# A change to a kernel

A Trainium2 kernel in raw Bass. Each change is traced through the code before it is run; then its result is given, and at the end why.

## The inputs

From the reference program:

~~~python
kernel_name = 'mk_sandwich_d2_jaxref_r8_7ec8b8'
~~~

The reference program's inputs, by name, type and shape:

~~~text
L0_attn_x: float32 [16, 256, 128]
L0_attn_in_proj_w: float32 [128, 512]
L0_attn_conv_w: float32 [256, 4]
L0_attn_conv_b: float32 [256]
L0_attn_x_proj_w: float32 [256, 40]
L0_attn_dt_proj_w: float32 [8, 256]
L0_attn_dt_proj_b: float32 [256]
L0_attn_A_log: float32 [256, 16]
L0_attn_D_param: float32 [256]
L0_attn_out_proj_w: float32 [256, 128]
L0_ffn_wq: float32 [128, 128]
L0_ffn_bq: float32 [128]
L0_ffn_wk: float32 [128, 128]
L0_ffn_bk: float32 [128]
L0_ffn_wv: float32 [128, 128]
L0_ffn_bv: float32 [128]
L0_ffn_wo: float32 [128, 128]
L0_ffn_bo: float32 [128]
L0_ffn_ln1_g: float32 [128]
L0_ffn_ln1_b: float32 [128]
L0_ffn_ln2_g: float32 [128]
L0_ffn_ln2_b: float32 [128]
L0_ffn_wr: float32 [128, 8]
L0_ffn_w1: float32 [8, 128, 512]
L0_ffn_b1: float32 [8, 512]
L0_ffn_w2: float32 [8, 512, 128]
L0_ffn_b2: float32 [8, 128]
L1_attn_W_qkv: float32 [128, 384]
L1_attn_b_qkv: float32 [384]
L1_attn_W_out: float32 [128, 128]
L1_attn_b_out: float32 [128]
L1_ffn_wqkv: float32 [2, 128, 1536]
L1_ffn_q_scale: float32 [2, 64]
L1_ffn_k_scale: float32 [2, 64]
L1_ffn_wo: float32 [2, 512, 128]
L1_ffn_ln_g: float32 [2, 128]
L1_ffn_ln_b: float32 [2, 128]
L1_ffn_w1: float32 [2, 128, 682]
L1_ffn_b1: float32 [2, 682]
L1_ffn_w2: float32 [2, 341, 128]
L1_ffn_b2: float32 [2, 128]
~~~

## The kernel

This version passes the check below. Parts that the changes do not touch are left out, as marked.

~~~python
from contextlib import ExitStack
import numpy as np
import concourse.bass as bass
from concourse import mybir
F32 = mybir.dt.float32
BF16 = mybir.dt.bfloat16
I32, U32 = mybir.dt.int32, mybir.dt.uint32
ALU = mybir.AluOpType
ACT = mybir.ActivationFunctionType
AX = mybir.AxisListType
P = 128
NB, T, C = 16, 256, 128
NTOK = NB * T
EPS = 1e-5
ROW, NOWHERE = C + 1, 1.0e6
NE, CAP, PIVOT = 8, NTOK // 4, NTOK
LIST, NPAIR, FILL = 2 * NTOK, 2 * NTOK, 8
NFILL = 2 * CAP // (P * FILL)
def at_least(eng, sem, value):
    if not isinstance(value, int) or value > 0:
        eng.wait_ge(sem, value)
class Steps:
    def __init__(self, eng, sem, per=0):
        self.eng, self.sem, self.per, self.n, self.base = eng, sem, per, 0, 0
# ... lines 25 to 39 left out
    def ps(self, name, shape=(P, 512), dt=F32):
        return self.ctx.enter_context(self.nc.psum_tensor(f"{self.tag}_ps_{name}", list(shape), dt))
    def sem(self, name):
        self.sems.append(self.ctx.enter_context(self.nc.semaphore(f"{self.tag}_{name}")))
        return self.sems[-1]
# ... lines 45 to 56 left out
    bc = xp[:, :, 8:40]
    sel = np.zeros((96, 32, P), np.float32)
# ... lines 59 to 168 left out
def phase_mamba(nc, w, x_dram, x1_dram, slot_dram, y_dram):
    NG, GT, NCH, SQ = 8, 512, 4, 2
    NS, H, KC = 16, 2, 4
    AHEAD, B_AHEAD = 2, 2
    xv = x_dram.rearrange("(g c p) n -> g p c n", c=NCH, p=P)
    ov = x1_dram.rearrange("(g c p) n -> g p c n", c=NCH, p=P)
    with ExitStack() as ctx:
        m = Arena(nc, ctx, "m")
        ident = m.sb("ident", [P, P])
        in_w = m.sb("in_w", [P, 512])
        convb = m.sb("convb", [P, 256, KC])
        conv_w = m.sb("conv_w", [P, KC, 256])
        conv_b = m.sb("conv_b", [P, H])
        xp_w = m.sb("xp_w", [P, H, 104])
        dt_w = m.sb("dt_w", [P, 256])
        dt_b = m.sb("dt_b", [P, H])
        a_neg = m.sb("a_neg", [P, H, NS])
        d_col = m.sb("d_col", [P, H])
        d_diag = m.sb("d_diag", [P, H, P])
        out_w = m.sb("out_w", [P, H, C])
        sel = m.sb("sel", [96, 32, P], BF16)
        mhalf = m.sb("mhalf", [P, NCH])
        xt = m.sb("xt", [P, NG, NCH, C])
        void = m.sb("void", [P, FILL, ROW])
# ... lines 193 to 203 left out
        bc = [m.sb(f"bc{i}", [96, GT], BF16) for i in range(2)]
# ... lines 205 to 209 left out
        above = m.sb("above", [P, H, GT])
# ... lines 211 to 214 left out
        hs = [m.sb(f"hs{i}", [P, H, GT]) for i in range(2)]
        prod = [m.sb(f"prod{i}", [P, H, GT]) for i in range(2)]
        yg = m.sb("yg", [P, H, GT])
# ... lines 218 to 221 left out
        onmean, shift_out = m.sb("onmean", [P, NCH]), m.sb("shift_out", [P, NCH])
# ... lines 223 to 233 stand in the diff
        w_ready, a_exp = m.sem("w_ready"), m.sem("a_exp")
        var_ready, rstd_ready, xn_ready = m.sem("var_ready"), m.sem("rstd_ready"), m.sem("xn_ready")
        xT_ps, xT_sb, u_mm, u_sb = m.sem("xT_ps"), m.sem("xT_sb"), m.sem("u_mm"), m.sem("u_sb")
        bc_mm, bc_hi, rest_rd, bc_rd = m.sem("bc_mm"), m.sem("bc_hi"), m.sem("rest_rd"), m.sem("bc_rd")
        dt_mm, ln_sb, dt_rd, dtu_rd = m.sem("dt_mm"), m.sem("ln_sb"), m.sem("dt_rd"), m.sem("dtu_rd")
        be_mm, bo_mm, cc_mm, b_sb, da_rd = m.sem("be_mm"), m.sem("bo_mm"), m.sem("cc_mm"), m.sem("b_sb"), m.sem("da_rd")
        bue_rd = m.sem("bue_rd")
        bu_rd, scanned, prod_rd, y_acc = m.sem("bu_rd"), m.sem("scanned"), m.sem("prod_rd"), m.sem("y_acc")
        y_mm, yg_rd, out_mm = m.sem("y_mm"), m.sem("yg_rd"), m.sem("out_mm")
        ovar_ready, orstd_ready, on_rd = m.sem("ovar_ready"), m.sem("orstd_ready"), m.sem("on_rd")
# ... lines 244 to 256 stand in the diff
                                 (sel[:, :, :], w["sel"])):
                    sp.dma_start(dst, src).then_inc(w_in, 16)
# ... lines 259 to 267 stand in the diff
                yv = y_dram.rearrange("(i p r) n -> i p r n", p=P, r=FILL)
                sp.wait_ge(void_rd, 1)
                for e in range(NE):
                    sv = lists[e][PIVOT - CAP:PIVOT + CAP].rearrange("(i p r) n -> i p r n", p=P, r=FILL)
                    for i in range(NFILL):
# ... lines 273 to 279 stand in the diff
                for p in range(2):
                    sp.wait_ge(x1_out[p], 16 * NG // 2)
# ... lines 282 to 288 stand in the diff
                    nc.gpsimd.tensor_tensor(rstd[:, :], ve[:, :], mhalf[:, :], ALU.pow).then_inc(in_rstd, 1)
                    pool.wait_ge(in_rstd, g + 1)
                    nc.gpsimd.tensor_tensor(shift_in[:, :], nmean[:, :], rstd[:, :], ALU.mult).then_inc(rstd_ready, 1)
                def post_rstd(g):
                    pool.wait_ge(ovar_ready, g + 1)
                    at_least(pool, on_act, g)
                    nc.gpsimd.tensor_tensor(orstd[:, :], ove[:, :], mhalf[:, :], ALU.pow).then_inc(out_rstd, 1)
                    pool.wait_ge(out_rstd, g + 1)
                    nc.gpsimd.tensor_tensor(shift_out[:, :], onmean[:, :], orstd[:, :], ALU.mult).then_inc(orstd_ready, 1)
                def step(g, p, s):
                    n = g * NS + s
                    if s == 1:
                        pool.wait_ge(dtu_rd, g + 1)
                    pool.wait_ge(b_sb, (NS // 2) * g + s // 2 + 1)
                    at_least(pool, scanned, n - 1)
                    b2 = bsb[s // 2 % 4][:, :].unsqueeze(1).to_broadcast([P, H, GT])
                    nc.gpsimd.tensor_tensor(bu[s % 4][:, :, :], dtu[p][:, :, :], b2, ALU.mult).then_inc(bu_rd, 1)
# ... lines 306 to 334 stand in the diff
                def inner(g, p, j, taps=range(KC)):
                    bank = pr[(j + 1) % 2]
# ... lines 337 to 343 stand in the diff
                                  start=True, stop=True).then_inc(u_mm, 1)
                        return
                    for k in taps:
                        last = pe.matmul(bank2, conv_w[:, k, j * P:(j + 1) * P], xnT[:, :, k:k + T],
                                         start=(k == 0), stop=(k == KC - 1))
                    if KC - 1 in taps:
                        last.then_inc(u_mm, 1)
                def project(g, p):
                    pe.wait_ge(u_sb, 4 * g + 3)
                    for h in range(H):
                        last = pe.matmul(pr[1][0:104, :], xp_w[:, h, :], u[p][:, h, :], start=(h == 0), stop=(h == 1))
                    last.then_inc(bc_mm, 1)
                def step_size(g, p, h):
                    if h == 0:
                        pe.wait_ge(u_sb, 4 * g + 4)
                        pe.wait_ge(bc_hi, 2 * g + 2)
                    else:
                        pe.wait_ge(rest_rd, g + 1)
                    pe.matmul(pr[h][:, :], dt_w[96:104, h * P:(h + 1) * P], dtr[96:104, :],
                              start=True, stop=True).then_inc(dt_mm, 1)
                def b_row(g, p, s):
                    i = (NS // 2) * g + s // 2
                    if s == 0:
                        pe.wait_ge(bc_rd, g + 1)
                    if s % 2 == 0:
                        at_least(pe, bue_rd, i)
                        pe.matmul(b_ps[0][:, :], sel[:, s, :], bc[p][:, :], start=True, stop=True).then_inc(be_mm, 1)
                    else:
                        at_least(pe, b_sb, i)
# ... lines 373 to 380 stand in the diff
                    if s == 0:
                        at_least(pe, yg_rd, g)
                    for h in range(H):
                        last = pe.matmul(y_ps[h][:, :], ident[:, :], prod[s % 2][:, h, :], start=(s == 0), stop=False)
                    last.then_inc(y_acc, 1)
                def add_skip(g, p):
                    for h in range(H):
                        last = pe.matmul(y_ps[h][:, :], d_diag[:, h, :], u[p][:, h, :], start=False, stop=True)
# ... lines 389 to 449 stand in the diff
                    at_least(act, xT_ps, g)
                    for c in range(NCH):
                        last = nc.scalar.activation(xn[:, c, :], xt[:, g, c, :], ACT.Identity,
                                                    bias=shift_in[:, c:c + 1], scale=rstd[:, c:c + 1])
                    last.then_inc(xn_ready, 1)
                def post_norm(g):
                    act.wait_ge(orstd_ready, g + 1)
                    at_least(act, on_rd, g)
                    for c in range(NCH):
                        last = nc.scalar.activation(on[:, c, :], po[:, c * P:(c + 1) * P], ACT.Identity,
                                                    bias=shift_out[:, c:c + 1], scale=orstd[:, c:c + 1])
                    last.then_inc(on_act, 1)
                def bc_mid(g, p):
                    act.wait_ge(rest_rd, g + 1)
# ... lines 464 to 468 left out
                def copy_xT(g):
                    pool_view = pr[0][:, :].rearrange("p (q t) -> p q t", q=SQ)
                    act.wait_ge(xT_ps, g + 1)
                    at_least(act, u_mm, 4 * g)
                    nc.scalar.copy(xnT[:, :, KC - 1:], pool_view).then_inc(xT_sb, 1)
                def silu(g, p, j):
# ... lines 475 to 478 left out
                    if j < 2:
                        nc.scalar.activation(u[p][:, j, :], bank, ACT.Silu, bias=conv_b[:, j:j + 1]).then_inc(u_sb, 1)
# ... lines 481 to 484 left out
                def bc_high(g, p):
                    act.wait_ge(bc_mm, g + 1)
                    at_least(act, cc_mm, NS * (g - 1))
                    nc.scalar.copy(bc[p][:, :], pr[1][0:96, :]).then_inc(bc_hi, 1)
                    at_least(act, dt_mm, 2 * g)
                    nc.scalar.copy(dtr[96:104, :], pr[1][96:104, :]).then_inc(bc_hi, 1)
                def softplus(g, p):
                    own.turn(g)
                    for h in range(H):
                        act.wait_ge(dt_mm, 2 * g + h + 1)
# ... lines 495 to 501 stand in the diff
                    nc.scalar.activation(lnp[:, :, :], e_abs[:, :, :], ACT.Ln, bias=1.0).then_inc(ln_sb, 1)
                def b_copy(g, p, s):
                    if s % 2 == 1:
                        i = (NS // 2) * g + s // 2
# ... lines 506 to 508 left out
                def decay(g, p, s, h):
                    n = g * NS + s
                    if s == 0:
                        act.wait_ge(dt_rd, 2 * g + h + 1)
# ... lines 513 to 585 stand in the diff
                    for c in range(NCH):
                        pre_own.mark(dve.bn_stats(stat[:, c, :], xt[:, g, c, :]))
# ... lines 588 to 594 left out
                def split(g, p):
                    dve.wait_ge(bc_hi, 2 * g + 2)
                    dve.tensor_tensor(rest[:, :], pr[1][0:96, :], bc[p][:, :], ALU.subtract).then_inc(rest_rd, 1)
# ... lines 598 to 601 left out
                def step_size(g, p):
                    dve.wait_ge(ln_sb, g + 1)
                    at_least(dve, da_rd, 2 * NS * (g - 1))
                    dve.tensor_tensor(dt[p][:, :, :, :].rearrange("p h q t -> p h (q t)"), above[:, :, :], lnp[:, :, :],
                                      ALU.add).then_inc(dt_rd, 2)
                    dve.wait_ge(dt_rd, 2 * g + 2)
                    at_least(dve, bu_rd, NS // 2 * (g - 1))
                    dve.tensor_tensor(dtu[p][:, :, :], dt[p][:, :, :, :].rearrange("p h q t -> p h (q t)"),
                                      u[p][:, :, :], ALU.mult).then_inc(dtu_rd, 1)
# ... lines 611 to 619 left out
                def scan(g, p, s):
# ... lines 621 to 624 left out
                    at_least(dve, prod_rd, n - 1)
# ... lines 626 to 628 left out
                def times_c(g, p, s):
                    n = g * NS + s
# ... lines 631 to 637 stand in the diff
                    at_least(dve, out_mm, g)
                    dve.tensor_tensor(yg[:, 0, :], y_ps[0][:, :], gz[p][:, 0, :], ALU.mult)
                    dve.tensor_tensor(yg[:, 1, :], y_ps[1][:, :], gz[p][:, 1, :], ALU.mult).then_inc(yg_rd, 1)
                def post_stats(g):
                    post_own.turn(g)
                    dve.wait_ge(out_mm, g + 1)
                    for c in range(NCH):
                        post_own.mark(dve.bn_stats(ostat[:, c, :], po[:, c * P:(c + 1) * P]))
# ... lines 646 to 652 left out
                def post_add(g, p, n):
                    dve.wait_ge(on_act, g + 1)
                    at_least(dve, x1_out[p], n)
                    dve.tensor_tensor(xo[p][:, :, :], on[:, :, :], xt[:, g, :, :], ALU.add).then_inc(on_rd, 1)
                def body(g, p, first=False, last=0):
                    for k in range(NS // 2):
                        if last < 2:
                            if k == 5:
# ... lines 661 to 678 stand in the diff
                        elif last < 2:
# ... lines 680 to 697 stand in the diff
        m.clear_semaphores()
def phase_attention(nc, w, x1_dram, xa_dram, slot_dram, routes, placed):
    NH, HD, G, J, HP = 16, 8, 4, 4, 32
    NCH = T // P
    PIECES, LEAD = 4, 6
    MBANK = (1, 1, 1, 0)
    with ExitStack() as ctx:
        m = Arena(nc, ctx, "a")
        ident = m.sb("ident", [P, P])
# ... lines 707 to 712 left out
        mhalf = m.sb("mhalf", [P, NCH])
# ... lines 714 to 740 left out
        mask, before, place = (m.sb(n, [P, NCH, 2, NE]) for n in ("mask", "before", "place"))
# ... lines 742 to 751 left out
        w_in, scaled, w_ready = m.sem("w_in"), m.sem("scaled"), m.sem("w_ready")
        x_in = [m.sem(f"x_in{i}") for i in range(PIECES)]
# ... lines 754 to 769 left out
        with nc.Block() as block:
            @block.sync
            def _(sp):
                n = NB * NCH // PIECES
                xv = x1_dram.rearrange("(i c p) n -> i p c n", c=n, p=P)
                sp.dma_start(xn[:, 0:n, :], xv[0]).then_inc(x_in[0], 16)
# ... lines 776 to 779 left out
                for dst, name in loads:
                    sp.dma_start(dst[:], w[name]).then_inc(w_in, 16)
                for i in range(1, PIECES):
                    sp.dma_start(xn[:, i * n:(i + 1) * n, :], xv[i]).then_inc(x_in[i], 16)
# ... lines 784 to 790 stand in the diff
                for dst, src in zip(routes, (best, which, row, begin, begin_i)):
                    sp.dma_start(dst, src[:]).then_inc(route_out, 16)
# ... lines 793 to 797 left out
            def _(pool):
                pool.wait_ge(w_ready, 1)
                def power(src, dst, ready, done, b):
                    pool.wait_ge(ready, b + 1)
                    nc.gpsimd.tensor_tensor(dst[:, :], src[:, :], mhalf[:, :], ALU.pow).then_inc(done, 1)
# ... lines 803 to 829 left out
            def _(pe):
# ... lines 831 to 923 left out
                def project(b):
                    pe.wait_ge(o2_sb, b + 1)
                    for c in range(NCH):
                        last = pe.matmul(flat[1][:, c * P:(c + 1) * P], oT2[:, c * P:(c + 1) * P], wo[:, :],
                                         start=True, stop=True)
                    last.then_inc(wo_mm, 1)
# ... lines 930 to 1022 left out
# ... lines 1023 to 1029 stand in the diff
                body(NB - 1, 1, last=2)
# ... lines 1031 to 1034 left out
                project(NB - 1)
# ... lines 1036 to 1043 left out
            def _(act):
# ... lines 1045 to 1094 left out
                def turns(k):
                    body(2 * k, 0)
# ... lines 1097 to 1103 stand in the diff
                heads_out(NB - 1)
# ... lines 1105 to 1107 left out
            def _(dve):
# ... lines 1109 to 1115 left out
                dve.wait_ge(w_in, 16 * 19)
# ... lines 1117 to 1309 left out
                def turns(k):
                    body(2 * k, 0)
                    body(2 * k + 1, 1)
# ... lines 1313 to 1335 left out
def phase_experts(nc, w, x1_dram, xa_dram, routes, slot_dram, y_dram, x2_dram, ys_out):
    FD, NF = 512, 4
    NG, GT, NCH = 8, 512, 4
    NC = NTOK // P
    NT, NBUF = NE * CAP // GT, len(ys_out)
    KEPT = 0.8
    xv, xav = (d.rearrange("(c p) n -> p c n", p=P) for d in (x1_dram, xa_dram))
# ... lines 1343 to 1347 left out
        ident = m.sb("ident", [P, P])
# ... lines 1349 to 1355 left out
        mhalf = m.sb("mhalf", [P, NCH])
# ... lines 1357 to 1362 left out
        valid, gate = m.sb("valid", [P, NC, 2]), m.sb("gate", [P, NC, 2])
# ... lines 1364 to 1378 left out
        b_in, l_in, c_in, x_in = m.sem("b_in"), m.sem("l_in"), m.sem("c_in"), m.sem("x_in")
        w_in = [m.sem(f"w_in{e}") for e in range(NE)]
# ... lines 1381 to 1398 left out
                def weights(e):
                    sp.dma_start(w1[:, e, :], w["w1"][:, e, :]).then_inc(w_in[e], 16)
                    sp.dma_start(w2[:, e, :, :], w["w2"][:, e, :, :]).then_inc(w_in[e], 16)
# ... lines 1402 to 1638 left out
WTOK = HOP * (NWIN - 1) + WIN
def phase_windows(nc, w, x2_dram, x3_dram, r_dram):
    NT, TAIL, HD = 18, WTOK - P, 8
    NG, SQ, NCH = NB // 2, 2, 4
    SETS = ((0, 6), (6, 12), (12, 18))
    x_seq = x2_dram.rearrange("(b t) n -> b t n", t=T)
    xv, ov, rv = (d.rearrange("(g p c) n -> g p c n", c=NCH, p=P) for d in (x2_dram, x3_dram, r_dram))
    with ExitStack() as ctx:
        m = Arena(nc, ctx, "w")
        ident, off = m.sb("ident", [P, P]), m.sb("off", [P, P])
        wqkv, bqk, bv = m.sb("wqkv", [P, 3 * C]), m.sb("bqk", [P, 2 * C]), m.sb("bv", [P, 1])
        wx, bo = m.sb("wx", [P, NCH, 512]), m.sb("bo", [P, C])
        mhalf = m.sb("mhalf", [P, 6])
        xt = m.sb("xt", [P, NT, C])
# ... lines 1653 to 1673 left out
        w_in, x_in, w_rd, own_s, ln_s = m.sem("w_in"), [m.sem(f"x_in{i}") for i in range(3)], m.sem("w_rd"), m.sem("own_s"), m.sem("ln_s")
# ... lines 1675 to 1680 left out
        ri_rd, on_rd, oT_rd, y_mm, y_rd = (m.sem(n) for n in ("ri_rd", "on_rd", "oT_rd", "y_mm", "y_rd"))
        var1_rd, rstd1_rd, yn_rd, x3_rd, var2_rd, rstd2_rd, ro_rd = (
            m.sem(n) for n in ("var1_rd", "rstd1_rd", "yn_rd", "x3_rd", "var2_rd", "rstd2_rd", "ro_rd"))
        NW = 7
# ... lines 1685 to 1783 left out
                def project(g):
                    pe.wait_ge(oT_rd, g + 1)
                    at_least(pe, y_rd, g)
                    for h in range(4):
                        last = pe.matmul(y_ps[:, :], oT[:, h, :, :].rearrange("p k d -> p (k d)"), wx[:, h, :], start=(h == 0), stop=(h == 3))
                    last.then_inc(y_mm, 1)
# ... lines 1790 to 1953 left out
def phase_local_attention(nc, w, layer, r_dram, out_dram):
    NH, HD, NP, NCH = 8, 64, 4, 2
# ... lines 1956 to 1960 left out
    with ExitStack() as ctx:
        m = Arena(nc, ctx, tag)
        ident, identb = m.sb("ident", [P, P]), m.sb("identb", [P, P], BF16)
# ... lines 1964 to 1968 left out
        mhalf = m.sb("mhalf", [P, 2 * NH])
# ... lines 1970 to 1976 left out
        c1, c2 = ([m.sb(f"{n}{i}", [P, NH, HD]) for i in range(2)] for n in ("c1", "c2"))
# ... lines 1978 to 1992 left out
        w_in, w_rd, top_s = m.sem("w_in"), m.sem("w_rd"), m.sem("top_s")
# ... lines 1994 to 2001 left out
        NW, U, Q, K = 7, NCH * NP, 0, 1
        with nc.Block() as block:
            @block.sync
            def _(sp):
                for b in range(4):
                    sp.dma_start(rt[b][:, :, :], rv[b]).then_inc(r_in[b], 16)
                    if b == 0:
                        for dst, src in ((ident, w["ident"]), (identb, w["identb"]), (mask, w["band"]),
                                         (wqkv, wv_("wqkv")), (wo, wv_("wo")), (tab, w["rotary"]),
                                         (scale_row, wv_("qk_scale"))):
                            sp.dma_start(dst[:], src).then_inc(w_in, 16)
                def turn(b, i, p, more=True):
                    sp.wait_ge(ro_rd, NCH * (b + 1))
# ... lines 2015 to 2021 stand in the diff
# ... lines 2022 to 2025 left out
            def _(pool):
                pool.wait_ge(w_rd, 2)
                def inverse_norms(b, c):
# ... lines 2029 to 2035 left out
                    nc.gpsimd.tensor_tensor(qs[b % 2][:, c, :], sc[Q][:, :], mhalf[:, 0:NH], ALU.pow).then_inc(qs_rd, 1)
# ... lines 2037 to 2046 left out
            def _(pe):
# ... lines 2048 to 2053 left out
                def project(b, c, x):
                    n = NCH * b + c
                    if c == 0 and x == Q:
                        pe.wait_ge(hT_sb, 2 * (b + 1))
                    at_least(pe, xT_sb[x], (x + 1) * n)
                    pe.matmul(qk_ps[:, x, :], hT[:, c * P:(c + 1) * P], wqkv[:, x * INNER:(x + 1) * INNER],
                              start=True, stop=True).then_inc(x_mm[x], 1)
# ... lines 2061 to 2180 left out
                project(0, 1, Q)
                project(0, 1, K)
                pe.wait_ge(v_sb, 2)
                transpose_r(1, 1)
# ... lines 2185 to 2191 stand in the diff
                body(NB - 1, 3, last=2)
# ... lines 2193 to 2200 left out
            def _(act):
# ... lines 2202 to 2299 left out
                def turns(k):
                    for i in range(4):
# ... lines 2302 to 2308 stand in the diff
                p_copy(NB - 1, U - 2)
# ... lines 2310 to 2312 left out
            def _(dve):
                own = Steps(dve, pn_s, per=0)
                dve.memset(mhalf[:, :], -0.5)
# ... lines 2316 to 2319 left out
                dve.wait_ge(w_in, 16 * NW)
                for c in range(NCH):
                    ins = dve.tensor_tensor(tab[:, c, :, :, :], tab[:, c, :, :, :], scale_row[:, :, :, :], ALU.mult)
# ... lines 2323 to 2414 left out
                def turns(k):
                    for i in range(4):
# ... lines 2417 to 2423 stand in the diff
                divide(NB - 1, U - 1)
# ... lines 2425 to 2427 left out
def phase_local_ffn(nc, w, layer, r_dram, out_dram, x_dram=None):
    NG, NCH, GT, NF = 8, 4, 512, 3
# ... lines 2430 to 2432 left out
    xv = x_dram.rearrange("(g c p) n -> g p c n", c=NCH, p=P) if final else None
    wv_ = lambda name: w[f"{name}_{layer}"]
    with ExitStack() as ctx:
        m = Arena(nc, ctx, f"f{layer}")
        ident, down, carry = m.sb("ident", [P, P]), m.sb("down", [P, P]), m.sb("carry", [P, P])
        w1, w2 = m.sb("w1", [P, 2 * NF, P]), m.sb("w2", [P, NF, C])
        b1, b2 = m.sb("b1", [P, 2 * NF]), m.sb("b2", [P, C])
        lg, lb, mhalf = m.sb("lg", [P, 1]), m.sb("lb", [P, 1]), m.sb("mhalf", [P, NCH])
        rt = m.sb("rt", [P, NG, NCH, C])
        xt = m.sb("xt", [P, NG if final else 1, NCH, C])
# ... lines 2443 to 2457 left out
        w_in, w_rd = m.sem("w_in"), m.sem("w_rd")
# ... lines 2459 to 2463 left out
        NW, LOADS = 10, 2 if final else 1
        with nc.Block() as block:
            @block.sync
            def _(sp):
                def load(g, p):
                    at_least(sp, r_in[p], LOADS * 8 * (g - p))
                    sp.dma_start(rt[:, g, :, :], rv[g]).then_inc(r_in[p], 16)
                    if final:
                        sp.dma_start(xt[:, g, :, :], xv[g]).then_inc(r_in[p], 16)
                load(0, 0)
                for dst, src in ((ident, w["ident"]), (down, w["down"]), (carry, w["carry"]), (w1, wv_("w1p")),
                                 (w2, wv_("w2p")), (b1, wv_("b1p")), (b2, wv_("b2_row")), (lg, wv_("ln_g_col")),
# ... lines 2476 to 2485 stand in the diff
                for p in range(2):
                    sp.wait_ge(r_out[p], 16 * NG // 2)
            @block.gpsimd
            def _(pool):
                pool.wait_ge(w_rd, 1)
                def power(src, dst, ready, done, g):
                    pool.wait_ge(ready, g + 1)
# ... lines 2493 to 2499 stand in the diff
                if final:
# ... lines 2501 to 2503 left out
            def _(pe):
                pe.wait_ge(w_in, 16 * (NW - 1))
# ... lines 2506 to 2513 left out
                def transposes(g):
                    pe.wait_ge(hn_rd, g + 1)
                    at_least(pe, hT_sb, g)
                    for c in range(NCH):
                        last = pe.transpose(t_ps[:, c * P:(c + 1) * P], hn[:, c, :], ident[:, :])
                    last.then_inc(t_mm, 1)
# ... lines 2520 to 2535 left out
                def body(g, p, first=False, last=False):
                    for k in range(2 * NF):
                        hidden(g, p, k)
                        if k == 1 and not last:
                            shifted(g + 1, 1 - p)
                        if k == 3 and not first:
                            output(g - 1, 1 - p)
                    if not last:
                        transposes(g + 1)
# ... lines 2545 to 2547 left out
                def turns(k):
                    body(2 * k + 1, 1)
# ... lines 2550 to 2556 stand in the diff
            @block.scalar
            def _(act):
# ... lines 2559 to 2564 left out
                def affine(g, p):
                    act.wait_ge(t_mm, g + 1)
                    at_least(act, h_mm, 2 * NF * (g - 1))
                    nc.scalar.activation(hT[p][:, :], t_ps[:, :], ACT.Identity, bias=lb[:, 0:1], scale=lg[:, 0:1]).then_inc(hT_sb, 1)
                def gelu(g, p, f):
                    act.wait_ge(h_mm, 2 * NF * g + 2 * f + 1)
                    at_least(act, hid_rd, NF * (g - 2) + f + 1)
                    nc.scalar.activation(gl[p][:, f, :], h_ps[(p + f) % 2][:, :], ACT.Gelu, bias=b1[:, NF + f:NF + f + 1]).then_inc(gl_rd, 1)
                def body(g, p, last=False):
                    gelu(g, p, 0)
                    if not last:
                        gather(g + 1, 1 - p)
                    gelu(g, p, 1)
                    gelu(g, p, 2)
                    if not last:
                        affine(g + 1, 1 - p)
                gather(0, 0)
# ... lines 2582 to 2588 stand in the diff
                body(NG - 1, 1, last=True)
            @block.vector
            def _(dve):
                ln = Steps(dve, ln_s, per=2 * NCH)
                end = Steps(dve, end_s, per=(2 * NCH + 2) if final else 1)
                dve.memset(mhalf[:, :], -0.5)
                dve.wait_ge(w_in, 16 * (NW - 1))
# ... lines 2596 to 2617 left out
                def finish(g, p):
# ... lines 2619 to 2638 left out
                    for c in range(NCH):
                        ins = dve.tensor_scalar(on[:, c, :], rn[:, c, :], mv2[:, c, 0:1], rstd2[:, c:c + 1], ALU.subtract, ALU.mult)
                    end.mark(ins)
                    end.settle()
                    dve.tensor_tensor(ro[p][:, :, :], on[:, :, :], xt[:, g, :, :], ALU.add).then_inc(ro_rd, 1)
                def body(g, p, first=False, last=False):
                    gated(g, p, 0)
                    if not last:
                        norm(g + 1, 1 - p)
                    gated(g, p, 1)
                    if not first:
                        finish(g - 1, 1 - p)
                    gated(g, p, 2)
                norm(0, 0)
                body(0, 0, first=True)
                def turns(k):
                    body(2 * k + 1, 1)
# ... lines 2656 to 2662 stand in the diff
        m.clear_semaphores()
def build_program(nc, w, out):
# ... lines 2665 to 2668 left out
    slots, ys = scratch("slots", (NE * LIST, ROW)), scratch("ys", (NPAIR, C))
# ... lines 2670 to 2698 left out
~~~

## The check

Each version is built for the chip and then run in the instruction-level simulator with its race detector on. The run must end, and the outputs must be finite and agree with the reference within bounds. A version can fail by a data race, a semaphore race, a deadlock, NaN or inf, wrong values, a read of memory that it has not written, or a refusal by the build. The simulator fills memory that was never written with NaN and refuses most reads of bytes that still belong to an earlier tile.

## Change 1, to the kernel above

~~~diff
--- before.py
+++ after.py
@@ -223,11 +223,12 @@
         on = m.sb("on", [P, NCH, C])
         xo = [m.sb(f"xo{i}", [P, NCH, C]) for i in range(2)]
         b_ps = [m.ps(f"b_ps{i}") for i in range(2)]
-        c_ps = m.ps("c_ps")
+        c_ps = [m.ps(f"c_ps{i}") for i in range(2)]
         y_ps = [m.ps(f"y_ps{h}") for h in range(H)]
         pr = [m.ps(f"pr{i}") for i in range(2)]
-        po = m.ps("po")
-        w_in = m.sem("w_in")
+        po = pr[1]
+        w_in, id_in, conv_in = m.sem("w_in"), m.sem("id_in"), m.sem("conv_in")
+        conv_rd, pos_rd, mhalf_rd = m.sem("conv_rd"), m.sem("pos_rd"), m.sem("mhalf_rd")
         x_in = [m.sem(f"x_in{i}") for i in range(2)]
         x1_out = [m.sem(f"x1_out{i}") for i in range(2)]
         pre_step, post_step, act_step = m.sem("pre_step"), m.sem("post_step"), m.sem("act_step")
@@ -244,13 +245,15 @@
         void_rd, filled = m.sem("void_rd"), m.sem("filled")
         in_rstd, out_rstd = m.sem("in_rstd"), m.sem("out_rstd")
         on_act, mid_rd, rest2_rd = m.sem("on_act"), m.sem("mid_rd"), m.sem("rest2_rd")
-        NW = 11
+        NW = 8
         with nc.Block() as block:
             @block.sync
             def _(sp):
-                for dst, src in ((ident[:, :], w["ident"]), (in_w[:, :], w["L0_attn_in_proj_w"]),
-                                 (convb[:, :, :].rearrange("p d k -> p (d k)"), w["conv_rep"]),
-                                 (conv_b[:, :], w["conv_b_col"]),
+                sp.dma_start(xt[:, 0, :, :], xv[0]).then_inc(x_in[0], 16)
+                sp.dma_start(ident[:, :], w["ident"]).then_inc(id_in, 16)
+                sp.dma_start(in_w[:, :], w["L0_attn_in_proj_w"]).then_inc(conv_in, 16)
+                sp.dma_start(convb[:, :, :].rearrange("p d k -> p (d k)"), w["conv_rep"]).then_inc(conv_in, 16)
+                for dst, src in ((conv_b[:, :], w["conv_b_col"]),
                                  (xp_w[:, :, :], w["xp_w"]), (dt_w[96:104, :], w["L0_attn_dt_proj_w"]),
                                  (dt_b[:, :], w["dt_b_col"]), (a_neg[:, :, :], w["A_col"]),
                                  (d_col[:, :], w["D_col"]), (out_w[:, :, :], w["out_w"]),
@@ -259,9 +262,8 @@
                 def load(g, p):
                     at_least(sp, x_in[p], 8 * (g - p))
                     sp.dma_start(xt[:, g, :, :], xv[g]).then_inc(x_in[p], 16)
-                load(0, 0)
                 load(1, 1)
-                with sp.Fori(1, NG // 2) as k:
+                for k in range(1, NG // 2):
                     for p in range(2):
                         load(2 * k + p, p)
                 lists = slot_dram.rearrange("(e q) n -> e q n", e=NE)
@@ -273,7 +275,7 @@
                         sp.dma_start(sv[i], void[:, :, :]).then_inc(filled, 16)
                 for i in range(NPAIR // (P * FILL)):
                     sp.dma_start(yv[i], void[:, :, 0:C]).then_inc(filled, 16)
-                with sp.Fori(0, NG // 2) as k:
+                for k in range(0, NG // 2):
                     for p in range(2):
                         sp.wait_ge(on_rd, 2 * k + p + 1)
                         sp.dma_start(ov[2 * k + p], xo[p][:, :, :]).then_inc(x1_out[p], 16)
@@ -282,7 +284,6 @@
                 sp.wait_ge(filled, 16 * (NE * NFILL + NPAIR // (P * FILL)))
             @block.gpsimd
             def _(pool):
-                pool.wait_ge(w_ready, 1)
                 def pre_rstd(g):
                     pool.wait_ge(var_ready, g + 1)
                     at_least(pool, xn_ready, g)
@@ -306,29 +307,27 @@
                 def body(g, p, first=False, last=0):
                     for s in range(3, NS, 2):
                         step(g, p, s)
-                        if s == 7 and not first:
-                            post_rstd(g - 1)
-                    if last < 1:
-                        pre_rstd(g + 2)
+                        if s == 11 and last < 1:
+                            pre_rstd(g + 2)
+                    if not first:
+                        post_rstd(g - 1)
                     if last < 2:
                         step(g + 1, 1 - p, 1)
+                pool.wait_ge(mhalf_rd, 1)
                 pre_rstd(0)
                 pre_rstd(1)
                 step(0, 0, 1)
                 body(0, 0, first=True)
-                body(1, 1)
-                with pool.Fori(1, NG // 2 - 1) as k:
-                    body(2 * k, 0)
-                    body(2 * k + 1, 1)
+                for g in range(1, NG - 2):
+                    body(g, g % 2)
                 body(NG - 2, 0, last=1)
                 body(NG - 1, 1, last=2)
                 post_rstd(NG - 1)
             @block.tensor
             def _(pe):
-                pe.wait_ge(w_ready, 1)
                 def transposes(g, p):
                     pe.wait_ge(xn_ready, g + 1)
-                    at_least(pe, dt_rd, 2 * g - 1)
+                    at_least(pe, pos_rd, g)
                     for c in range(NCH):
                         last = pe.transpose(pr[0][:, c * P:(c + 1) * P], xn[:, c, :], ident[:, :])
                     last.then_inc(xT_ps, 1)
@@ -337,7 +336,8 @@
                     bank2 = bank[:, :].rearrange("p (q t) -> p q t", q=SQ)
                     if j == 0 and 0 in taps:
                         pe.wait_ge(xT_sb, g + 1)
-                        at_least(pe, dt_rd, 2 * g)
+                        at_least(pe, on_act, g - 2)
+                        at_least(pe, rest_rd, g)
                     if j >= 2:
                         pe.wait_ge(u_sb, 4 * g + j - 1)
                         pe.matmul(bank2, in_w[:, j * P:(j + 1) * P], xnT[:, :, KC - 1:KC - 1 + T],
@@ -373,8 +373,8 @@
                         pe.matmul(b_ps[1][:, :], sel[:, s, :], bc[p][:, :], start=True, stop=True).then_inc(bo_mm, 1)
                 def c_row(g, p, s):
                     n = g * NS + s
-                    at_least(pe, prod_rd, n)
-                    pe.matmul(c_ps[:, :], sel[:, NS + s, :], bc[p][:, :], start=True, stop=True).then_inc(cc_mm, 1)
+                    at_least(pe, prod_rd, n - 1)
+                    pe.matmul(c_ps[s % 2][:, :], sel[:, NS + s, :], bc[p][:, :], start=True, stop=True).then_inc(cc_mm, 1)
                 def add_state(g, p, s):
                     n = g * NS + s
                     pe.wait_ge(prod_rd, n + 1)
@@ -389,61 +389,67 @@
                     last.then_inc(y_mm, 1)
                 def out_proj(g):
                     pe.wait_ge(yg_rd, g + 1)
-                    at_least(pe, on_rd, g)
+                    if g + 1 < NG:
+                        pe.wait_ge(pos_rd, g + 2)
+                    else:
+                        pe.wait_ge(on_act, g)
                     for c in range(NCH):
                         for h in range(H):
                             last = pe.matmul(po[:, c * P:(c + 1) * P], yg[:, h, c * P:(c + 1) * P], out_w[:, h, :],
                                              start=(h == 0), stop=(h == 1))
                     last.then_inc(out_mm, 1)
                 def body(g, p, first=False, last=False):
+                    q = 1 - p
                     for s in range(NS):
-                        c_row(g, p, s)
+                        if s + 1 < NS:
+                            c_row(g, p, s + 1)
+                        elif not last:
+                            c_row(g + 1, q, 0)
                         if s + B_AHEAD + 1 < NS:
                             b_row(g, p, s + B_AHEAD + 1)
                         elif not last:
-                            b_row(g + 1, 1 - p, s + B_AHEAD + 1 - NS)
+                            b_row(g + 1, q, s + B_AHEAD + 1 - NS)
                         if s > 0:
                             add_state(g, p, s - 1)
-                        if s == 3 and not first:
+                        if s == 12 and not first:
                             out_proj(g - 1)
                         if not last:
+                            if s == 0:
+                                transposes(g + 1, q)
                             if s == 2:
-                                transposes(g + 1, 1 - p)
-                            if 3 <= s < 7:
-                                inner(g + 1, 1 - p, (s - 3) // 2, range(KC // 2) if s % 2 else range(KC // 2, KC))
+                                inner(g + 1, q, 0)
+                            if s == 3:
+                                inner(g + 1, q, 1)
+                            if s == 5:
+                                inner(g + 1, q, 2)
+                                inner(g + 1, q, 3)
                             if s == 7:
-                                inner(g + 1, 1 - p, 2)
-                                inner(g + 1, 1 - p, 3)
-                            if s == 8:
-                                project(g + 1, 1 - p)
+                                project(g + 1, q)
                             if s == 9:
-                                step_size(g + 1, 1 - p, 0)
-                                step_size(g + 1, 1 - p, 1)
+                                step_size(g + 1, q, 0)
+                            if s == 10:
+                                step_size(g + 1, q, 1)
                     add_state(g, p, NS - 1)
                     add_skip(g, p)
+                pe.wait_ge(id_in, 16)
                 transposes(0, 0)
+                pe.wait_ge(conv_rd, 1)
                 for j in range(4):
                     inner(0, 0, j)
+                pe.wait_ge(w_ready, 1)
                 project(0, 0)
                 step_size(0, 0, 0)
                 step_size(0, 0, 1)
-                for s in range(2):
+                for s in range(B_AHEAD + 1):
                     b_row(0, 0, s)
-                b_row(0, 0, 2)
+                c_row(0, 0, 0)
                 body(0, 0, first=True)
-                def turns(k):
-                    body(2 * k + 1, 1)
-                    body(2 * k + 2, 0)
-                for k in range(0, 1):
-                    turns(k)
-                with pe.Fori(1, NG // 2 - 1) as k:
-                    turns(k)
+                for g in range(1, NG - 1):
+                    body(g, g % 2)
                 body(NG - 1, 1, last=True)
                 out_proj(NG - 1)
             @block.scalar
             def _(act):
-                act.wait_ge(w_in, 16 * NW)
-                nc.scalar.activation(a_neg[:, :, :], a_neg[:, :, :], ACT.Exp).then_inc(a_exp, 1)
                 own = Steps(act, act_step, per=3)
                 def pre_norm(g):
                     act.wait_ge(rstd_ready, g + 1)
@@ -495,7 +501,8 @@
                         own.mark(nc.scalar.activation(e_abs[:, h, :], pr[h][:, :], ACT.Abs, bias=dt_b[:, h:h + 1]))
                     at_least(act, dt_rd, 2 * g)
                     for h in range(H):
-                        nc.scalar.activation(above[:, h, :], pr[h][:, :], ACT.Relu, bias=dt_b[:, h:h + 1])
+                        last = nc.scalar.activation(above[:, h, :], pr[h][:, :], ACT.Relu, bias=dt_b[:, h:h + 1])
+                    last.then_inc(pos_rd, 1)
                     own.settle()
                     own.mark(nc.scalar.activation(e_abs[:, :, :], e_abs[:, :, :], ACT.Exp, scale=-1.0))
                     own.settle()
@@ -513,73 +520,84 @@
                     at_least(act, scanned, n - 3)
                     nc.scalar.activation(da[s % 4][:, h, :, 1:], dt[p][:, h, :, 1:], ACT.Exp,
                                          scale=a_neg[:, h, s:s + 1]).then_inc(da_rd, 1)
-                def body(g, p, first=False, last=False):
+                def body(g, p, first=False, last=0):
                     for s in range(NS):
                         if s + B_AHEAD < NS:
                             b_copy(g, p, s + B_AHEAD)
-                        elif not last:
+                        elif last < 2:
                             b_copy(g + 1, 1 - p, s + B_AHEAD - NS)
                         for h in range(H):
                             if s + AHEAD < NS:
                                 decay(g, p, s + AHEAD, h)
-                            elif not last:
+                            elif last < 2:
                                 decay(g + 1, 1 - p, s + AHEAD - NS, h)
-                        if not first and s == 10:
-                            post_norm(g - 1)
-                        if not last:
-                            if s == 0:
-                                pre_norm(g + 1)
+                        if s == 0 and g > 1:
+                            post_norm(g - 2)
+                        if last < 1 and s == 14:
+                            pre_norm(g + 2)
+                        if last < 2:
+                            if s == 2:
+                                copy_xT(g + 1)
                             if s == 4:
-                                copy_xT(g + 1)
+                                silu(g + 1, 1 - p, 0)
+                            if s == 5:
+                                silu(g + 1, 1 - p, 1)
                             if s == 7:
-                                for j in range(4):
-                                    silu(g + 1, 1 - p, j)
-                            if s == 8:
+                                silu(g + 1, 1 - p, 2)
+                                silu(g + 1, 1 - p, 3)
+                            if s == 9:
                                 bc_high(g + 1, 1 - p)
-                            if s == 9:
-                                softplus(g + 1, 1 - p)
                             if s == 11:
                                 bc_mid(g + 1, 1 - p)
+                                softplus(g + 1, 1 - p)
                             if s == 13:
                                 bc_low(g + 1, 1 - p)
-                act.wait_ge(w_ready, 1)
                 pre_norm(0)
                 copy_xT(0)
+                act.wait_ge(w_in, 16 * NW)
+                nc.scalar.activation(a_neg[:, :, :], a_neg[:, :, :], ACT.Exp).then_inc(a_exp, 1)
                 for j in range(4):
                     silu(0, 0, j)
                 bc_high(0, 0)
                 bc_mid(0, 0)
                 bc_low(0, 0)
                 softplus(0, 0)
+                act.wait_ge(w_ready, 1)
                 for s in range(B_AHEAD):
                     b_copy(0, 0, s)
                 for s in range(AHEAD):
                     for h in range(H):
                         decay(0, 0, s, h)
+                pre_norm(1)
                 body(0, 0, first=True)
-                with act.Fori(0, NG // 2 - 1) as k:
-                    body(2 * k + 1, 1)
-                    body(2 * k + 2, 0)
-                body(NG - 1, 1, last=True)
-                post_norm(NG - 1)
+                for g in range(1, NG - 2):
+                    body(g, g % 2)
+                body(NG - 2, 0, last=1)
+                body(NG - 1, 1, last=2)
+                for g in range(NG - 2, NG):
+                    post_norm(g)
             @block.vector
             def _(dve):
                 pre_own = Steps(dve, pre_step, per=2 * NCH)
                 post_own = Steps(dve, post_step, per=2 * NCH)
-                dve.memset(void[:, :, 0:C], 0.0)
-                dve.memset(void[:, :, C:ROW], NOWHERE).then_inc(void_rd, 1)
-                dve.memset(mhalf[:, :], -0.5)
+                dve.memset(mhalf[:, :], -0.5).then_inc(mhalf_rd, 1)
                 dve.memset(xnT[:, :, 0:KC - 1], 0.0)
                 for i in range(4):
                     dve.memset(da[i][:, :, :, 0:1], 0.0)
-                dve.wait_ge(w_in, 16 * NW)
-                dve.wait_ge(a_exp, 1)
-                for k in range(KC):
-                    dve.tensor_tensor(conv_w[:, k, :], in_w[:, 0:256], convb[:, :, k], ALU.mult)
-                for h in range(H):
-                    dve.tensor_scalar(d_diag[:, h, :], ident[:, :], d_col[:, h:h + 1], None, ALU.mult)
-                dve.tensor_scalar(a_neg[:, :, :], a_neg[:, :, :], -1.0, None, ALU.mult).then_inc(w_ready, 1)
-                dve.wait_ge(w_ready, 1)
+                def weights():
+                    dve.wait_ge(conv_in, 32)
+                    for k in range(KC):
+                        ins = dve.tensor_tensor(conv_w[:, k, :], in_w[:, 0:256], convb[:, :, k], ALU.mult)
+                    ins.then_inc(conv_rd, 1)
+                    dve.wait_ge(id_in, 16)
+                    dve.wait_ge(w_in, 16 * NW)
+                    for h in range(H):
+                        dve.tensor_scalar(d_diag[:, h, :], ident[:, :], d_col[:, h:h + 1], None, ALU.mult)
+                    dve.wait_ge(a_exp, 1)
+                    dve.tensor_scalar(a_neg[:, :, :], a_neg[:, :, :], -1.0, None, ALU.mult).then_inc(w_ready, 1)
+                    dve.wait_ge(w_ready, 1)
+                    dve.memset(void[:, :, 0:C], 0.0)
+                    dve.memset(void[:, :, C:ROW], NOWHERE).then_inc(void_rd, 1)
                 def pre_stats(g, p, n):
                     pre_own.turn(g)
                     dve.wait_ge(x_in[p], n)
@@ -631,7 +649,7 @@
                     dve.wait_ge(cc_mm, n + 1)
                     dve.wait_ge(scanned, n + 1)
                     at_least(dve, y_acc, n - 1)
-                    c2 = c_ps[:, :].unsqueeze(1).to_broadcast([P, H, GT])
+                    c2 = c_ps[s % 2][:, :].unsqueeze(1).to_broadcast([P, H, GT])
                     dve.tensor_tensor(prod[s % 2][:, :, :], hs[s % 2][:, :, :], c2, ALU.mult).then_inc(prod_rd, 1)
                 def gate(g, p):
                     dve.wait_ge(y_mm, g + 1)
@@ -661,18 +679,18 @@
                                 split(g + 1, 1 - p)
                             if k == 6:
                                 split_low(g + 1)
+                            if k == 7:
                                 step_size(g + 1, 1 - p)
-                        if last < 1 and k == 7:
+                        if last < 1 and k == 4:
                             pre_stats(g + 2, p, 8 * (g + 2 - p) + 16)
-                        if not first:
-                            if k == 1:
-                                gate(g - 1, 1 - p)
-                            if k == 3:
-                                post_stats(g - 1)
-                            if k == 6:
-                                post_add(g - 1, 1 - p, 8 * (g - 1 - (1 - p)))
+                        if k == 7 and not first:
+                            post_stats(g - 1)
+                        if k == 1 and g > 1:
+                            post_add(g - 2, p, 8 * (g - 2 - p))
                         scan(g, p, 2 * k)
                         scan(g, p, 2 * k + 1)
+                        if k == 0 and not first:
+                            gate(g - 1, 1 - p)
                         times_c(g, p, 2 * k)
                         if 2 * k + 2 < NS:
                             drive(g, p, 2 * k + 2)
@@ -680,18 +698,18 @@
                             drive(g + 1, 1 - p, 0)
                         times_c(g, p, 2 * k + 1)
                 pre_stats(0, 0, 16)
+                weights()
                 pre_stats(1, 1, 16)
                 split(0, 0)
                 split_low(0)
                 step_size(0, 0)
                 drive(0, 0, 0)
                 body(0, 0, first=True)
-                body(1, 1)
-                with dve.Fori(1, NG // 2 - 1) as k:
-                    body(2 * k, 0)
-                    body(2 * k + 1, 1)
+                for g in range(1, NG - 2):
+                    body(g, g % 2)
                 body(NG - 2, 0, last=1)
                 body(NG - 1, 1, last=2)
+                post_add(NG - 2, 0, 8 * (NG - 2))
                 gate(NG - 1, 1)
                 post_stats(NG - 1)
                 post_add(NG - 1, 1, 16 * (NG // 2 - 1))
@@ -784,7 +802,7 @@
                 def store(b, p):
                     sp.wait_ge(xa_rd, b + 1)
                     sp.dma_start(xav[b], xa[p][:, :, :]).then_inc(xa_out[p], 16)
-                with sp.Fori(0, NB // 2) as k:
+                for k in range(0, NB // 2):
                     store(2 * k, 0)
                     store(2 * k + 1, 1)
                 sp.wait_ge(begin_rd, 1)
@@ -1023,7 +1041,7 @@
                 queries(1)
                 body(0, 0, first=True)
                 body(1, 1, early=True)
-                with pe.Fori(1, NB // 2 - 1) as k:
+                for k in range(1, NB // 2 - 1):
                     body(2 * k, 0)
                     body(2 * k + 1, 1)
                 body(NB - 2, 0, last=1)
@@ -1097,7 +1115,7 @@
                     body(2 * k + 1, 1)
                 for k in range(1, 2):
                     turns(k)
-                with act.Fori(2, NB // 2 - 1) as k:
+                for k in range(2, NB // 2 - 1):
                     turns(k)
                 body(NB - 2, 0, last=1)
                 body(NB - 1, 1, last=2)
@@ -2015,7 +2033,7 @@
                     sp.dma_start(ov[b], ro[p][:, :, :]).then_inc(r_out[p], 16)
                     if more:
                         sp.dma_start(rt[i][:, :, :], rv[b + 4]).then_inc(r_in[i], 16)
-                with sp.Fori(0, NB // 4 - 1) as k:
+                for k in range(0, NB // 4 - 1):
                     for i in range(4):
                         turn(4 * k + i, i, i % 2)
                 for i in range(4):
@@ -2185,7 +2203,7 @@
                 turn_q(0, 1)
                 body(0, 0, first=True)
                 body(1, 1)
-                with pe.Fori(0, NB // 4 - 1) as k:
+                for k in range(0, NB // 4 - 1):
                     for i in range(4):
                         body(4 * k + 2 + i, (2 + i) % 4)
                 body(NB - 2, 2, last=1)
@@ -2302,7 +2320,7 @@
                         body(4 * k + 2 + i, (2 + i) % 4)
                 for k in range(0, 1):
                     turns(k)
-                with act.Fori(1, NB // 4 - 1) as k:
+                for k in range(1, NB // 4 - 1):
                     turns(k)
                 body(NB - 2, 2, last=1)
                 body(NB - 1, 3, last=2)
@@ -2417,7 +2435,7 @@
                         body(4 * k + 2 + i, (2 + i) % 4)
                 for k in range(0, 1):
                     turns(k)
-                with dve.Fori(1, NB // 4 - 1) as k:
+                for k in range(1, NB // 4 - 1):
                     turns(k)
                 body(NB - 2, 2, last=1)
                 body(NB - 1, 3, last=2)
@@ -2476,10 +2494,10 @@
                                  (lb, wv_("ln_b_col"))):
                     sp.dma_start(dst[:], src).then_inc(w_in, 16)
                 load(1, 1)
-                with sp.Fori(1, NG // 2) as k:
+                for k in range(1, NG // 2):
                     for p in range(2):
                         load(2 * k + p, p)
-                with sp.Fori(0, NG // 2) as k:
+                for k in range(0, NG // 2):
                     for p in range(2):
                         sp.wait_ge(ro_rd, 2 * k + p + 1)
                         sp.dma_start(ov[2 * k + p], ro[p][:, :, :]).then_inc(r_out[p], 16)
@@ -2493,7 +2511,7 @@
                     nc.gpsimd.tensor_tensor(dst[:, :], src[:, :], mhalf[:, :], ALU.pow).then_inc(done, 1)
                 for g in range(2):
                     power(ve, rstd, var_rd, rstd_rd, g)
-                with pool.Fori(0, NG - 2) as g:
+                for g in range(0, NG - 2):
                     power(ve, rstd, var_rd, rstd_rd, g + 2)
                     if final:
                         power(ve2, rstd2, var2_rd, rstd2_rd, g)
@@ -2550,7 +2568,7 @@
                     body(2 * k + 2, 0)
                 for k in range(0, 1):
                     turns(k)
-                with pe.Fori(1, NG // 2 - 1) as k:
+                for k in range(1, NG // 2 - 1):
                     turns(k)
                 body(NG - 1, 1, last=True)
                 output(NG - 1, 1)
@@ -2582,7 +2600,7 @@
                 affine(0, 0)
                 body(0, 0)
                 body(1, 1)
-                with act.Fori(1, NG // 2 - 1) as k:
+                for k in range(1, NG // 2 - 1):
                     body(2 * k, 0)
                     body(2 * k + 1, 1)
                 body(NG - 2, 0)
@@ -2656,7 +2674,7 @@
                     body(2 * k + 2, 0)
                 for k in range(0, 1):
                     turns(k)
-                with dve.Fori(1, NG // 2 - 1) as k:
+                for k in range(1, NG // 2 - 1):
                     turns(k)
                 body(NG - 1, 1, last=True)
                 finish(NG - 1, 1)
~~~

### Trace

1. Hunks in order.
 - PSUM: `c_ps` becomes two banks and `po = pr[1]`. New semaphores are `id_in`, `conv_in`, `conv_rd`, `pos_rd`, `mhalf_rd`. `NW` goes from 11 to 8.
 - Sync: the load of group 0, `ident`, `in_w` and `convb` come first on their own semaphores; `Fori` becomes `for`.
 - Pool: `w_ready` gives way to `mhalf_rd`; `pre_rstd` and `post_rstd` move.
 - PE: new waits in `transposes`, `inner` and `out_proj`; `c_row` runs one step ahead; `out_proj(g - 1)` moves from s=3 to s=12; the stages of group g+1 move.
 - ACT: `pos_rd` is added in `softplus`; `post_norm(g - 2)` runs at s=0; the stages are re-timed.
 - DVE: `weights()`, `gate` after the first scans, `post_stats` at k=7, `post_add(g - 2)` at k=1.
 - Other phases: `Fori` becomes `for` with the same ranges.

2. PSUM space. Before: b_ps 2, c_ps 1, y_ps 2, pr 2, po 1, which is 8 banks. After: 2+2+2+2 = 8. The eight banks per partition suffice, but `po` now shares a bank with every other user of `pr[1]`.

3. Weight start-up. The `w_in` loop holds conv_b, xp_w, dt_w, dt_b, a_neg, d_col, out_w and sel, eight DMAs, matching `NW = 8`. `conv_in` gets 2×16 = 32, matching `dve.wait_ge(conv_in, 32)`. PE reads `ident` after `id_in`, and `conv_w`, `in_w` and the memset columns of `xnT` after `conv_rd`, whose increment follows those memsets on DVE. `xp_w` is read after `w_ready`, which follows `w_in`. ACT waits `w_in` before the Exp and `silu`, and `w_ready` before `decay`. Pool reads `mhalf` after `mhalf_rd`. Every read has its writer first.

4. Can start-up deadlock? DVE in `weights()` waits `a_exp`. ACT reaches that Exp after `pre_norm(0)` and `copy_xT(0)`, which need `pre_stats(0)` (before `weights()`), Pool, and PE's `transposes(0, 0)` (only `id_in` and `xn_ready`). No cycle.

5. `c_ps`: `c_row` for n writes bank s%2 and waits `prod_rd` n-1, so products 0..n-2 are finished; the last reader of that bank is product n-2. `c_row(g+1, 0)` at s=15 has n=16(g+1) and its bank was last read by product s=14. Closed by `at_least(pe, prod_rd, n - 1)`. It also reads `bc[q]`; the lines of `bc_low` and `bc_rd` are left out, but `b_row` at s=13 waits `bc_rd` g+2 first.

6. `pr[0]` within body g: `transposes(g+1)` at s=0 waits `pos_rd` g+1, so softplus(g) has read both banks. `inner` 1 writes `pr[0]` after `xT_sb` g+2. `inner` 3 waits `u_sb` 4(g+1)+2, so `silu` 1 has read. `step_size` h=0 waits `u_sb` 4(g+1)+4, so `silu` 3 has read. Ordered.

7. `pr[1]` up to s=10: `inner` 0 at s=2 waits `on_act` g-1, meaning post_norm(g-2) has read `po`, and post_stats(g-2) precedes that through `ovar_ready` and `orstd_ready`. It also waits `rest_rd` g+1. `inner` 2 waits `silu` 0 and `project` waits `silu` 2. `step_size` h=1 at s=10 waits `rest_rd` g+2, after `bc_hi`. Ordered, and at s=10 `pr[1]` holds the step-size product of group g+1, for softplus(g+1).

8. Does `out_proj(g - 1)` at s=12 wait for softplus(g+1) to read that product? Its parameter is g-1, so `pe.wait_ge(pos_rd, g + 2)` asks for g+1. Each softplus adds one: softplus(0) makes 1 and softplus(g+1) makes g+2. For g=1: out_proj(0) waits `pos_rd` 2, met by softplus(1), but `pr[1]` holds step_size(2, h=1), which softplus(2) reads and marks with 3. The same value 2 was already waited on by `transposes(2)` at s=0 of this body, so the wait adds nothing. A middle body, g=4: out_proj(3) waits 5; softplus(5) makes 6. For the last body, g=7: out_proj(6) waits 8, and softplus(7) makes 8, correct there since no further step size is computed.

9. Does another wait order it by transitivity? PE at s=12 runs `c_row(g, 13)`, needing `prod_rd` 16g+12; that is times_c of s=11, whose decay ACT issued at s=9. `b_row(15)` waits `b_sb` 8g+7, given by b_copy(13), which ACT issues at s=11 ahead of `bc_mid` and `softplus`. `add_state(11)` needs `prod_rd` 16g+12 again. `b_row(14)` at s=11 waits `bue_rd` for the drive of s=12, on DVE in k=5. DVE meets softplus(g+1) only through `ln_sb` in `step_size` at k=7. `yg_rd` g comes from `gate` at k=0. None follows softplus(g+1).

10. So TensorE writes `pr[1]` while ScalarE's Abs and Relu on `pr[h][:, :]` with h=1 may be reading it. The Trainium skill's PSUM page says two engines on one bank and quadrant are not arbitrated and must be guarded by semaphore. ACT meanwhile has two Abs and two Relu of 512 columns, while PE only has to pass two short steps; early overwriting would also corrupt the step sizes.

11. Remaining places. out_proj(6) in the last body lacks an `on_act` wait against post_norm(5); yet `b_row(15)` there waits a copy that ACT issues after post_norm(5) at s=0, with ScalarE a strict FIFO. out_proj(7) waits `on_act` 7, after post_norm(6). ACT's tail runs post_norm(6) on Pool's post_rstd(6); DVE's post_add(6) precedes gate(7), with no cycle. In the middle, post_stats(g-1) at k=7 needs out_mm from PE s=12, which needs products only to s=11. The loops replaced in other phases keep their trips.

12. Weighing: nothing found stops the build or hangs the run. The first certain fault is the unordered write by out_proj(0) in body 1 to the bank that softplus(2) reads, repeated through body 6. Wrong step sizes could follow, but the race is met first. The forecast is a data race on `pr[1]`.

Verdict before the run: it fails with a data race (chance of passing: 4 in 100).

### Result

The version failed with a data race.

~~~text
PsumBankConflict: PSUM bank conflict (core 0): PE WRITE(m_ps_pr1) and the earlier Activation READ(m_ps_pr1) both use PSUM bank 7, partitions 0-31, and nothing orders them: the earlier instruction is Activation instruction #133 and engine PE is only synchronized with Activation instructions through #125.
Prior Instruction I-1901 : ACT Activation out=[dt.float32@m_above_set+512:[[1024, 128], [1, 512]]] in=[dt.float32@m_ps_pr1_set:[[512, 128], [1, 512]], dt.float32@m_dt_b_set+1:[[2, 128], [1, 1]], 1, 0] func=ActivationFunctionType.Relu  update:S[m_pos_rd]++1
Current Instruction I-699 :  PE Matmult wait:S[m_pos_rd]>=2 out=[dt.float32@m_ps_pr1_set:[[512, 128], [1, 128]]] in=[dt.float32@m_out_w_set:[[256, 128], [1, 128]], dt.float32@m_yg_set:[[1024, 128], [1, 128]]] start_tensor_calc=True stop_tensor_calc=False tile_size=(128, 128) tile_position=(0, 0) 
~~~

## Trying a fix

Step 8 found this fault. The Matmult waiting for `m_pos_rd` >= 2 is its `out_proj(0)`; the Relu reading `m_ps_pr1` is `softplus(2)`, ACT instruction #133 against a synchronized #125. The wait must count the softplus one group later, and still order the last two groups.

~~~diff
--- before.py
+++ after.py
@@ -390,6 +390,6 @@
                 def out_proj(g):
                     pe.wait_ge(yg_rd, g + 1)
-                    if g + 1 < NG:
-                        pe.wait_ge(pos_rd, g + 2)
+                    if g + 2 < NG:
+                        pe.wait_ge(pos_rd, g + 3)
                     else:
                         pe.wait_ge(on_act, g)
~~~

`out_proj(0)` now waits for 3, the mark of `softplus(2)`; the largest count, for g=5, is 8, which exists. `out_proj(6)` takes `on_act` 6, whose `post_norm(5)` follows `softplus(7)` on ACT. ACT reaches softplus at s=11 using PE work only through s=10, so no cycle appears. Hidden risks are the stages whose waits are left out, such as `silu` and `bc_low`; the printed ones check out. Chance of passing: 82 in 100.

The patched version passed the check.

The run confirms that waiting for softplus(g+2) removes the race; the patched version was not run on a chip. The patch cures the fault and keeps the shared bank and the position at s=12. It gives up the overlap of `out_proj` for groups 0 to 5 with the Abs and Relu of softplus(g+2). For g=6, `on_act` 6 replaces `pos_rd` 8; no run tested that replacement alone.

## Why change 1 failed

The rule that decides the case is that a TensorE write may not overlap a ScalarE read in one PSUM bank and quadrant. It comes from the message and from the Trainium skill's PSUM page, by which such an overlap raises an error and the read mostly returns wrong data. A chip would be exposed too whenever the two meet (not run). Before the change, `po = m.ps("po")` was a separate bank.

The trace in hindsight. The forecast before the first run was right. Step 8 decided the case and holds: it counted the wait of out_proj(0) against the mark of softplus(2).

Step 9, which looked for another wait and found none, rests partly on left-out lines, among them the increments in `b_copy` and `drive`, waits in `scan`, and all of `split_low`. Step 5 leans on `bc_low`, also left out. The failing run supports step 9's conclusion for body 1; it stopped before the later bodies. The trace named no second fault, and the run of the patched version met none.

To carry over. When a PSUM buffer is merged into a bank with other users, take each write to it and compute which group's read the wait value proves finished; that wait, or another that orders the write directly or through other engines, must cover the bank's latest earlier reader, here softplus(g+2) for out_proj(g) in the middle bodies, not softplus(g+1).
